# Rescheduling of the ternary weight preparation and of the activation quantisation across the attention units

A Trainium2 kernel in Tile, reviewed for correctness before it was run.

## The reference

~~~python
import numpy as np
import jax
import jax.numpy as jnp
def _softmax(x, axis=-1):
    return jax.nn.softmax(x, axis=axis)
def _gelu(x):
    return jax.nn.gelu(x, approximate=True)
def _silu(x):
    return jax.nn.silu(x)
def _sigmoid(x):
    return jax.nn.sigmoid(x)
def _layernorm(x, axis=-1, eps=1e-05):
    m = jnp.mean(x, axis=axis, keepdims=True)
    v = jnp.var(x, axis=axis, keepdims=True)
    return (x - m) / jnp.sqrt(v + eps)
def _scatter_add(tgt, idx, src, axis=0):
    return tgt.at[idx].add(src)
def _segment_sum(src, seg, n):
    return jax.ops.segment_sum(src, seg, n)
kernel_name = 'mk_decoder_postln_d1_seqx_r4_c090d8'
def setup_inputs(seed: int=0):
    np.random.seed(seed)
    _w = jnp.asarray
    def _rec_inputs():
        import jax
        import jax.numpy as jnp
        _rk = jax.random.key(seed)
        x = -4.161e-06 + 1 * jax.random.normal(jax.random.fold_in(_rk, 1), (4, 512, 512), jnp.float32)
        _lenS = 512 - jax.random.randint(jax.random.fold_in(_rk, 7), (4,), 0, max(1, 512 // 4) + 1, jnp.int32)
        _lenS2 = 64 - jax.random.randint(jax.random.fold_in(_rk, 8), (4,), 0, max(1, 64 // 4) + 1, jnp.int32)
        _ctx_2048P = jax.random.normal(jax.random.fold_in(_rk, 11), (4, 16, 512), jnp.float32)
        _ctx_2048c = jax.random.dirichlet(jax.random.fold_in(_rk, 511), 0.3 * jnp.ones((16,), jnp.float32), (4, 64))
        _ctx_2048t = jnp.einsum('bsk,bkd->bsd', _ctx_2048c, _ctx_2048P)
        _ctx_2048t = _ctx_2048t * jax.lax.rsqrt(jnp.mean(jnp.square(_ctx_2048t)) + 1e-12) * 0.953939
        ctx_2048 = -0.000192764 + 0.999654 * (_ctx_2048t + 0.3 * jax.random.normal(jax.random.fold_in(_rk, 611), (4, 64, 512), jnp.float32))
        return (x, ctx_2048)
    x, ctx_2048 = _rec_inputs()
    def _L0_attn_setup():
        import jax, jax.numpy as jnp
        import numpy as np
        EMBED_DIM = 512
        NUM_HEADS = 32
        HEAD_DIM = EMBED_DIM // NUM_HEADS
        BATCH = 2
        SEQ_LEN = 512
        key = jax.random.key(seed)
        ks = jax.random.split(key, 5)
        scale = 1.0 / np.sqrt(EMBED_DIM)
        x = jax.random.normal(ks[0], (BATCH, SEQ_LEN, EMBED_DIM), dtype=jnp.float32)
        Wq = jax.random.normal(ks[1], (EMBED_DIM, EMBED_DIM), dtype=jnp.float32) * scale
        Wk = jax.random.normal(ks[2], (EMBED_DIM, EMBED_DIM), dtype=jnp.float32) * scale
        Wv = jax.random.normal(ks[3], (EMBED_DIM, EMBED_DIM), dtype=jnp.float32) * scale
        Wo = jax.random.normal(ks[4], (EMBED_DIM, EMBED_DIM), dtype=jnp.float32) * scale
        return {'x': x, 'Wq': Wq, 'Wk': Wk, 'Wv': Wv, 'Wo': Wo}
    _L0_attn_all = _L0_attn_setup()
    _L0_attn_in = {k: v for k, v in _L0_attn_all.items() if k in ('Wq', 'Wk', 'Wv', 'Wo')}
    del _L0_attn_all
    def _L0_xattn_setup():
        import jax, jax.numpy as jnp
        import numpy as np
        FP8_MAX = 448.0
        EPS = 1e-05
        def _fp8_roundtrip(x):
            return x.astype(jnp.float8_e4m3fn).astype(jnp.float32)
        def _div_clamp_fp8(x, scale):
            y = jnp.clip(x.astype(jnp.float32) / scale, -FP8_MAX, FP8_MAX)
            y = y.astype(jnp.bfloat16).astype(jnp.float32)
            return _fp8_roundtrip(y)
        def _ln(x, w, b):
            mu = jnp.mean(x, axis=-1, keepdims=True)
            var = jnp.mean(jnp.square(x - mu), axis=-1, keepdims=True)
            return (x - mu) * jax.lax.rsqrt(var + EPS) * w + b
        def _fp8_linear_pertensor(x, wq, w_scale, in_scale):
            xq = _div_clamp_fp8(x, in_scale)
            return jnp.einsum('bsi,oi->bso', xq * in_scale, wq) * w_scale
        def _gqa(q, k, v):
            scale = 1.0 / np.sqrt(q.shape[-1])
            scores = jnp.einsum('bsghd,btgd->bghst', q, k) * scale
            p = jax.nn.softmax(scores, axis=-1)
            return jnp.einsum('bghst,btgd->bsghd', p, v)
        key = jax.random.key(seed)
        ks = jax.random.split(key, 8)
        B, S, SC, H, NH, G, D = (2, 512, 128, 512, 16, 8, 128)
        def qw(k, out_f, in_f):
            w = jax.random.normal(k, (out_f, in_f), jnp.float32) * 0.02
            sc = jnp.max(jnp.abs(w)) / FP8_MAX
            return (_fp8_roundtrip(w / sc), sc.astype(jnp.float32))
        wq, wq_s = qw(ks[0], NH * D, H)
        wqx, wqx_s = qw(ks[1], NH * D, H)
        wk, wk_s = qw(ks[2], G * D, H)
        wv, wv_s = qw(ks[3], G * D, H)
        wproj, wp_s = qw(ks[4], H, 2 * NH * D)
        return {'hidden_states': jax.random.normal(ks[5], (B, S, H), jnp.float32), 'cond': jax.random.normal(ks[6], (B, SC, H), jnp.float32), 'ln_w': jnp.ones((H,), jnp.float32), 'ln_b': jnp.zeros((H,), jnp.float32), 'wq': wq, 'wq_scale': wq_s, 'q_in_scale': jnp.full((H,), 0.05, jnp.float32), 'wqx': wqx, 'wqx_scale': wqx_s, 'qx_in_scale': jnp.full((H,), 0.05, jnp.float32), 'wk': wk, 'wk_scale': wk_s, 'k_in_scale': jnp.full((H,), 0.05, jnp.float32), 'wv': wv, 'wv_scale': wv_s, 'v_in_scale': jnp.full((H,), 0.05, jnp.float32), 'w_kv_x': jax.random.normal(ks[7], (2 * G * D, H), jnp.float32) * 0.02, 'qln_w': jnp.ones((D,), jnp.float32), 'qln_b': jnp.zeros((D,), jnp.float32), 'kln_w': jnp.ones((D,), jnp.float32), 'kln_b': jnp.zeros((D,), jnp.float32), 'qxln_w': jnp.ones((D,), jnp.float32), 'qxln_b': jnp.zeros((D,), jnp.float32), 'kxln_w': jnp.ones((D,), jnp.float32), 'kxln_b': jnp.zeros((D,), jnp.float32), 'wproj': wproj, 'proj_w_scale': wp_s, 'proj_in_scale': jnp.asarray(0.05, jnp.float32), 'proj_smooth': jnp.full((2 * NH * D,), 0.05, jnp.float32)}
    _L0_xattn_all = _L0_xattn_setup()
    _L0_xattn_in = {k: v for k, v in _L0_xattn_all.items() if k in ('ln_w', 'ln_b', 'wq', 'wq_scale', 'q_in_scale', 'wqx', 'wqx_scale', 'qx_in_scale', 'wk', 'wk_scale', 'k_in_scale', 'wv', 'wv_scale', 'v_in_scale', 'w_kv_x', 'qln_w', 'qln_b', 'kln_w', 'kln_b', 'qxln_w', 'qxln_b', 'kxln_w', 'kxln_b', 'wproj', 'proj_w_scale', 'proj_in_scale', 'proj_smooth')}
    del _L0_xattn_all
    def _L0_ffn_setup():
        import jax, jax.numpy as jnp
        import numpy as np
        EPS = 1e-05
        def _quant_weight(w):
            scale = jnp.clip(jnp.mean(jnp.abs(w)), EPS, None)
            wq = jnp.clip(jnp.round(w / scale), -1.0, 1.0) * scale
            return w + jax.lax.stop_gradient(wq - w)
        def _quant_act(x):
            scale = 127.0 / jnp.clip(jnp.max(jnp.abs(x), axis=-1, keepdims=True), EPS, None)
            xq = jnp.clip(jnp.round(x * scale), -128.0, 127.0) / scale
            return x + jax.lax.stop_gradient(xq - x)
        def bitlinear(x, w):
            return jnp.einsum('btc,oc->bto', _quant_act(x), _quant_weight(w))
        key = jax.random.key(seed)
        k1, k2, k3 = jax.random.split(key, 3)
        B, T, C, F = (2, 1024, 512, 2048)
        x = jax.random.normal(k1, (B, T, C), dtype=jnp.float32)
        w_gate_up = jax.random.normal(k2, (2 * F, C), dtype=jnp.float32) * 0.02
        w_down = jax.random.normal(k3, (C, F), dtype=jnp.float32) * 0.02
        return {'x': x, 'w_gate_up': w_gate_up, 'w_down': w_down}
    _L0_ffn_all = _L0_ffn_setup()
    _L0_ffn_in = {k: v for k, v in _L0_ffn_all.items() if k in ('w_gate_up', 'w_down')}
    del _L0_ffn_all
    return {'x': x, 'ctx_2048': ctx_2048, 'L0_attn_Wq': _L0_attn_in['Wq'], 'L0_attn_Wk': _L0_attn_in['Wk'], 'L0_attn_Wv': _L0_attn_in['Wv'], 'L0_attn_Wo': _L0_attn_in['Wo'], 'L0_xattn_ln_w': _L0_xattn_in['ln_w'], 'L0_xattn_ln_b': _L0_xattn_in['ln_b'], 'L0_xattn_wq': _L0_xattn_in['wq'], 'L0_xattn_wq_scale': _L0_xattn_in['wq_scale'], 'L0_xattn_q_in_scale': _L0_xattn_in['q_in_scale'], 'L0_xattn_wqx': _L0_xattn_in['wqx'], 'L0_xattn_wqx_scale': _L0_xattn_in['wqx_scale'], 'L0_xattn_qx_in_scale': _L0_xattn_in['qx_in_scale'], 'L0_xattn_wk': _L0_xattn_in['wk'], 'L0_xattn_wk_scale': _L0_xattn_in['wk_scale'], 'L0_xattn_k_in_scale': _L0_xattn_in['k_in_scale'], 'L0_xattn_wv': _L0_xattn_in['wv'], 'L0_xattn_wv_scale': _L0_xattn_in['wv_scale'], 'L0_xattn_v_in_scale': _L0_xattn_in['v_in_scale'], 'L0_xattn_w_kv_x': _L0_xattn_in['w_kv_x'], 'L0_xattn_qln_w': _L0_xattn_in['qln_w'], 'L0_xattn_qln_b': _L0_xattn_in['qln_b'], 'L0_xattn_kln_w': _L0_xattn_in['kln_w'], 'L0_xattn_kln_b': _L0_xattn_in['kln_b'], 'L0_xattn_qxln_w': _L0_xattn_in['qxln_w'], 'L0_xattn_qxln_b': _L0_xattn_in['qxln_b'], 'L0_xattn_kxln_w': _L0_xattn_in['kxln_w'], 'L0_xattn_kxln_b': _L0_xattn_in['kxln_b'], 'L0_xattn_wproj': _L0_xattn_in['wproj'], 'L0_xattn_proj_w_scale': _L0_xattn_in['proj_w_scale'], 'L0_xattn_proj_in_scale': _L0_xattn_in['proj_in_scale'], 'L0_xattn_proj_smooth': _L0_xattn_in['proj_smooth'], 'L0_ffn_w_gate_up': _L0_ffn_in['w_gate_up'], 'L0_ffn_w_down': _L0_ffn_in['w_down']}
def reference(x, ctx_2048, L0_attn_Wq, L0_attn_Wk, L0_attn_Wv, L0_attn_Wo, L0_xattn_ln_w, L0_xattn_ln_b, L0_xattn_wq, L0_xattn_wq_scale, L0_xattn_q_in_scale, L0_xattn_wqx, L0_xattn_wqx_scale, L0_xattn_qx_in_scale, L0_xattn_wk, L0_xattn_wk_scale, L0_xattn_k_in_scale, L0_xattn_wv, L0_xattn_wv_scale, L0_xattn_v_in_scale, L0_xattn_w_kv_x, L0_xattn_qln_w, L0_xattn_qln_b, L0_xattn_kln_w, L0_xattn_kln_b, L0_xattn_qxln_w, L0_xattn_qxln_b, L0_xattn_kxln_w, L0_xattn_kxln_b, L0_xattn_wproj, L0_xattn_proj_w_scale, L0_xattn_proj_in_scale, L0_xattn_proj_smooth, L0_ffn_w_gate_up, L0_ffn_w_down):
    import jax
    import jax.numpy as jnp
    def _L0_attn_ref(x, Wq, Wk, Wv, Wo):
        import jax, jax.numpy as jnp
        import numpy as np
        EMBED_DIM = 512
        NUM_HEADS = 32
        HEAD_DIM = EMBED_DIM // NUM_HEADS
        BATCH = 2
        SEQ_LEN = 512
        q = jnp.einsum('bse,ef->bsf', x, Wq)
        k = jnp.einsum('bse,ef->bsf', x, Wk)
        v = jnp.einsum('bse,ef->bsf', x, Wv)
        qT = jnp.swapaxes(q, 1, 2)
        kT = jnp.swapaxes(k, 1, 2)
        vT = jnp.swapaxes(v, 1, 2)
        attn_scores = jnp.einsum('bes,bfs->bef', qT, kT) / np.sqrt(HEAD_DIM)
        attn_weights = jax.nn.softmax(attn_scores, axis=-1)
        attn_output = jnp.einsum('bef,bfs->bes', attn_weights, vT)
        attn_output = jnp.swapaxes(attn_output, 1, 2)
        return jnp.einsum('bse,ef->bsf', attn_output, Wo)
    def _L0_xattn_ref(hidden_states, cond, ln_w, ln_b, wq, wq_scale, q_in_scale, wqx, wqx_scale, qx_in_scale, wk, wk_scale, k_in_scale, wv, wv_scale, v_in_scale, w_kv_x, qln_w, qln_b, kln_w, kln_b, qxln_w, qxln_b, kxln_w, kxln_b, wproj, proj_w_scale, proj_in_scale, proj_smooth):
        import jax, jax.numpy as jnp
        import numpy as np
        FP8_MAX = 448.0
        EPS = 1e-05
        def _fp8_roundtrip(x):
            return x.astype(jnp.float8_e4m3fn).astype(jnp.float32)
        def _div_clamp_fp8(x, scale):
            y = jnp.clip(x.astype(jnp.float32) / scale, -FP8_MAX, FP8_MAX)
            y = y.astype(jnp.bfloat16).astype(jnp.float32)
            return _fp8_roundtrip(y)
        def _ln(x, w, b):
            mu = jnp.mean(x, axis=-1, keepdims=True)
            var = jnp.mean(jnp.square(x - mu), axis=-1, keepdims=True)
            return (x - mu) * jax.lax.rsqrt(var + EPS) * w + b
        def _fp8_linear_pertensor(x, wq, w_scale, in_scale):
            xq = _div_clamp_fp8(x, in_scale)
            return jnp.einsum('bsi,oi->bso', xq * in_scale, wq) * w_scale
        def _gqa(q, k, v):
            scale = 1.0 / np.sqrt(q.shape[-1])
            scores = jnp.einsum('bsghd,btgd->bghst', q, k) * scale
            p = jax.nn.softmax(scores, axis=-1)
            return jnp.einsum('bghst,btgd->bsghd', p, v)
        b, s, _ = hidden_states.shape
        sc = cond.shape[1]
        d = qln_w.shape[0]
        nh = wq.shape[0] // d
        g = wk.shape[0] // d
        hpg = nh // g
        ln_out = _ln(hidden_states, ln_w, ln_b)
        q = _fp8_linear_pertensor(ln_out, wq, wq_scale, q_in_scale).reshape(b, s, g, hpg, d)
        q = _ln(q, qln_w, qln_b)
        k = _fp8_linear_pertensor(ln_out, wk, wk_scale, k_in_scale).reshape(b, s, g, d)
        k = _ln(k, kln_w, kln_b)
        v = _fp8_linear_pertensor(ln_out, wv, wv_scale, v_in_scale).reshape(b, s, g, d)
        core = _gqa(q, k, v).reshape(b, s, nh * d)
        qx = _fp8_linear_pertensor(ln_out, wqx, wqx_scale, qx_in_scale).reshape(b, s, g, hpg, d)
        qx = _ln(qx, qxln_w, qxln_b)
        kvx = jnp.einsum('bsi,oi->bso', cond, w_kv_x)
        kx, vx = jnp.split(kvx, 2, axis=-1)
        kx = _ln(kx.reshape(b, sc, g, d), kxln_w, kxln_b)
        vx = vx.reshape(b, sc, g, d)
        xout = _gqa(qx, kx, vx).reshape(b, s, nh * d)
        cat = jnp.concatenate([core, xout], axis=-1)
        catq = _div_clamp_fp8(cat, proj_smooth)
        return jnp.einsum('bsi,oi->bso', catq, wproj) * (proj_in_scale * proj_w_scale)
    def _L0_ffn_ref(x, w_gate_up, w_down):
        import jax, jax.numpy as jnp
        import numpy as np
        EPS = 1e-05
        def _quant_weight(w):
            scale = jnp.clip(jnp.mean(jnp.abs(w)), EPS, None)
            wq = jnp.clip(jnp.round(w / scale), -1.0, 1.0) * scale
            return w + jax.lax.stop_gradient(wq - w)
        def _quant_act(x):
            scale = 127.0 / jnp.clip(jnp.max(jnp.abs(x), axis=-1, keepdims=True), EPS, None)
            xq = jnp.clip(jnp.round(x * scale), -128.0, 127.0) / scale
            return x + jax.lax.stop_gradient(xq - x)
        def bitlinear(x, w):
            return jnp.einsum('btc,oc->bto', _quant_act(x), _quant_weight(w))
        h = bitlinear(x, w_gate_up)
        a, b = jnp.split(h, 2, axis=-1)
        h = jax.nn.silu(a) * b
        return bitlinear(h, w_down)
    x = _layernorm(x + _L0_attn_ref(x, L0_attn_Wq, L0_attn_Wk, L0_attn_Wv, L0_attn_Wo), axis=-1)
    x = _layernorm(x + _L0_xattn_ref(x, ctx_2048, L0_xattn_ln_w, L0_xattn_ln_b, L0_xattn_wq, L0_xattn_wq_scale, L0_xattn_q_in_scale, L0_xattn_wqx, L0_xattn_wqx_scale, L0_xattn_qx_in_scale, L0_xattn_wk, L0_xattn_wk_scale, L0_xattn_k_in_scale, L0_xattn_wv, L0_xattn_wv_scale, L0_xattn_v_in_scale, L0_xattn_w_kv_x, L0_xattn_qln_w, L0_xattn_qln_b, L0_xattn_kln_w, L0_xattn_kln_b, L0_xattn_qxln_w, L0_xattn_qxln_b, L0_xattn_kxln_w, L0_xattn_kxln_b, L0_xattn_wproj, L0_xattn_proj_w_scale, L0_xattn_proj_in_scale, L0_xattn_proj_smooth), axis=-1)
    x = _layernorm(x + _L0_ffn_ref(x, L0_ffn_w_gate_up, L0_ffn_w_down), axis=-1)
    return x
_drawn_inputs = setup_inputs
def setup_inputs(seed=0):
    import zlib
    import numpy as np
    out = dict(_drawn_inputs(seed))
    spreads = {'L0_xattn_ln_w': (1.0, 0.588),
     'L0_xattn_ln_b': (0.0, 0.1),
     'L0_xattn_q_in_scale': (0.05000000074505806, 0.6),
     'L0_xattn_qx_in_scale': (0.05000000074505806, 0.6),
     'L0_xattn_k_in_scale': (0.05000000074505806, 0.6),
     'L0_xattn_v_in_scale': (0.05000000074505806, 0.6),
     'L0_xattn_qln_w': (1.0, 0.6),
     'L0_xattn_qln_b': (0.0, 0.8),
     'L0_xattn_kln_w': (1.0, 0.6),
     'L0_xattn_kln_b': (0.0, 0.8),
     'L0_xattn_qxln_w': (1.0, 0.6),
     'L0_xattn_qxln_b': (0.0, 0.621),
     'L0_xattn_kxln_w': (1.0, 0.6),
     'L0_xattn_kxln_b': (0.0, 0.8),
     'L0_xattn_proj_smooth': (0.05000000074505806, 0.2)}
    factors = {}
    for name, (base, spread) in spreads.items():
        noise = np.random.default_rng([zlib.crc32(name.encode()), seed]).standard_normal(out[name].shape)
        drawn = base * np.exp(spread * noise) if base else spread * noise
        out[name] = jnp.asarray(drawn.astype(out[name].dtype))
    for name, factor in factors.items():
        out[name] = (out[name] * factor).astype(out[name].dtype)
    return out
~~~

## The kernel before

This version passed the check below.

Parts that the change does not touch are left out, as marked.

~~~python
import math
from contextlib import ExitStack
import concourse.bass as bass
import concourse.tile as tile
from concourse import mybir
from concourse._compat import with_exitstack
from concourse.masks import make_identity
F32 = mybir.dt.float32
BF16 = mybir.dt.bfloat16
I32 = mybir.dt.int32
U16 = mybir.dt.uint16
F32R = mybir.dt.float32r
AF = mybir.ActivationFunctionType
ALU = mybir.AluOpType
AX = mybir.AxisListType
PSUM = bass.MemoryType.PSUM
P = 128
B, S, C = 4, 512, 512
SC = 64
NT = B * S // P
TPB = S // P
KC = C // P
G, HPG, D = 8, 2, 128
NH = G * HPG
F = 2048
FC = F // P
EPS = 1e-5
RND = 1.5 * 2.0**23
LN_W, LN_B = 0, 4
IN_SCALE = 8
SMOOTH = 24
QLN_W, QLN_B, QXLN_W, QXLN_B, KLN_W, KLN_B, KXLN_W, KXLN_B = range(56, 64)
NPAR = 64
WQ_S, WQX_S, WK_S, WV_S, PW_S, PIN_S = range(6)
# ... lines 35 to 53 left out
):
    nc = tc.nc
    sm_scale = 1.0 / math.sqrt(D)
    GP = G // 2
    nc.scalar.preload_act_table_set("natural_log_exp_and_others")
    def pool_in(stack, name, bufs, **kw):
        return stack.enter_context(tc.tile_pool(name=name, bufs=bufs, **kw))
    L, R = dict(side="left", reuse_waits="tile"), dict(side="right", reuse_waits="tile")
# ... lines 62 to 65 left out
    ident = const.tile([P, P], F32, name="ident")
    make_identity(nc, ident)
    nhalf = const.tile([P, 8], F32, name="nhalf")
    nc.vector.memset(nhalf, -0.5)
    x1d = [keep.tile([P, C], F32, name=f"x1d{t}", tag=f"x1d{t}") for t in range(NT)]
    x2d = [keep.tile([P, C], F32, name=f"x2d{t}", tag=f"x2d{t}") for t in range(NT)]
    def load_x(b, src, queue=nc.gpsimd):
        xb = [xres.tile([P, C], F32, name="x", tag="x") for _ in range(TPB)]
# ... lines 74 to 76 left out
    def rstd_of(var, scale=1.0):
        n = var.shape[1]
        y = small.tile([P, n], F32, name="rstd", tag=f"rstd{n}")
# ... lines 80 to 82 left out
    def layernorm(tiles, dsts):
        n = len(tiles)
        st = small.tile([P, n, 6], F32, name="ln_st", tag=f"ln_st{n}")
        mv = small.tile([P, n, 2], F32, name="ln_mv", tag=f"ln_mv{n}")
# ... lines 87 to 97 left out
    par_t = const.tile([P, NPAR], F32, name="par_t")
    scal_t = const.tile([P, 6], F32, name="scal_t")
    inv_t = const.tile([P, SMOOTH + 2 * NH - IN_SCALE], F32, name="inv_t")
    psc_t = const.tile([P, 1], F32, name="psc_t")
    lsc_t = const.tile([P, 16], F32, name="lsc_t")
    qp_t = const.tile([P, 4], F32, name="qp_t")
    mag_t = const.tile([P, 48], F32, name="mag_t")
    tsc_t = const.tile([P, 2], F32, name="tsc_t")
    tinv_t = const.tile([P, 2], F32, name="tinv_t")
    rest_t = const.tile([P, 4 * G], F32, name="rest_t")
    flag_t = const.tile([P, 1], I32, name="flag_t")
    nrnd = const.tile([P, 1], F32, name="nrnd")
    nc.vector.memset(nrnd, -RND)
    ones = const.tile([P, P], F32, name="ones")
    nc.vector.memset(ones, 1.0)
    ident_h = const.tile([P, P], BF16, name="ident_h")
# ... lines 114 to 125 left out
    def fp8_quant(dst, parts, n):
        y = fqp.tile([P, n * S], BF16, name="fq_y", bufs=4)
        m = fqp.tile([P, n * S], BF16, name="fq_m")
# ... lines 129 to 135 left out
    def quantise_steps(xb, ps_pool, tag):
        qa, xh, lns = {}, [], []
        def normalise():
            xh.extend(hat.tile([P, C], F32, name="xh", tag="hat") for _ in range(TPB))
            layernorm(xb, xh)
        def turn(c):
            pt = ps_pool.tile([P, 4, P], F32, name="pt", tag=tag)
            for i in range(TPB):
                nc.tensor.transpose(pt[:, i, :], xh[i][:, c * P : (c + 1) * P], ident)
            ln = lnp.tile([P, S], F32, name="lnT")
# ... lines 146 to 148 left out
            )
            lns.append(ln)
        def quantise(w, c0):
            if c0 == 0:
                qa[w] = quants.tile([P, KC, S], F32R, name="qa", tag="qa")
# ... lines 154 to 161 left out
    wl_d = {
        (gp, w, c): keep.tile([P, 2, C], F32, name="wl_d", tag=f"wl{gp}_{w}_{c}")
        for gp in range(GP) for w in range(3) for c in range(KC)
    }
    wb_d = [keep.tile([P, 8, C], BF16, name="wb_d", tag=f"wb{gp}") for gp in range(GP)]
    kx_d = {(pr, g): keep.tile([P, P], F32, name="kx_d", tag=f"kx{pr}_{g}") for pr in range(2) for g in range(G)}
    vx_d = {(pr, g): keep.tile([P, D], F32, name="vx_d", tag=f"vx{pr}_{g}") for pr in range(2) for g in range(G)}
# ... lines 169 to 175 left out
    w_q, w_k, w_vT, w_o = (wA.tile([P, KC, C], F32, name=n, tag=n) for n in ("wq1", "wk1", "wvT", "wo1"))
# ... lines 177 to 189 left out
    def act(name):
        return actA.tile([P, 4, C], F32, name=name, tag="act")
    def product(lhs, rhs, done, n=C):
        ps = psA.tile([P, C], F32, name="psA_", tag="psA")
# ... lines 194 to 196 left out
    class Feature:
# ... lines 198 to 208 left out
        def mirror(self, r):
            if r:
                pt = psAt.tile([P, 4, P], F32, name="ptA", tag="ptA")
# ... lines 212 to 216 left out
        def turn(self, i):
            if i == 0:
                self.xT = act("xT")
            pt = psAt.tile([P, 4, P], F32, name="ptA", tag="ptA")
# ... lines 221 to 231 left out
        def scores(self):
            self.a = act("a1")
            def softmax(e, ps):
                nm = small.tile([P, 1], F32, name="nm")
                rs = small.tile([P, 1], F32, name="rsum")
# ... lines 237 to 266 left out
    def prepare_linear(gp, w, c):
        gs = slice(2 * gp, 2 * gp + 2)
        r = prep.tile([P, 4, D], F32, name="wr", bufs=6)
        if w < 2:
# ... lines 271 to 278 left out
        mean = small.tile([P, m], F32, name="w_mean", tag=f"w_mean{m}")
# ... lines 280 to 284 left out
        d = prep.tile([P, 2, C], F32R, name="wd")
        for j, n, k in ((0, 4, w),) if w < 2 else ((0, 2, 2), (2, 2, 3)):
# ... lines 287 to 289 left out
            )
        nc.sync.dma_start(wl_d[gp, w, c], d.bitcast(F32))
    def prepare_proj(g, j):
        r = prep.tile([P, C], F32, name="wr", bufs=6)
        nc.sync.dma_start(r, wproj[g, :, j, :])
        yield
        d = prep.tile([P, C], BF16, name="wb")
# ... lines 297 to 301 left out
    def load_context(g):
        wkv.append(prep.tile([P, KC, 2 * D], F32, name="wkv"))
        nc.gpsimd.dma_start(wkv[-1], wkvx[g])
    def prepare_context(g):
# ... lines 306 to 308 left out
        for pr in range(2):
            ps = psA.tile([P, C], F32, name="psA_", tag="psA")
# ... lines 311 to 315 left out
            st = small.tile([P, 6], F32, name="kx_st")
            mv = small.tile([P, 2], F32, name="kx_mv")
# ... lines 318 to 320 left out
            kv = prep.tile([P, 2, D], F32, name="kv", bufs=4)
            nc.vector.tensor_scalar(kv[:, 0, :], ps[:, :D], mv[:, 0:1], y, ALU.subtract, ALU.mult)
            nc.vector.tensor_copy(kv[:, 1, :], ps[:, D : 2 * D])
            nc.sync.dma_start(vx_d[pr, g], kv[:, 1, :])
            turned.append((pr, g, kv))
    def turn_context():
        pt = psAt.tile([P, 4, P], F32, name="ptA", tag="ptA")
        for j, (pr, g, kv) in enumerate(turned):
            nc.tensor.transpose(pt[:, j, :], kv[:, 0, :], ident)
        kT = prep.tile([P, 4, P], F32, name="kxT", bufs=1)
        n = len(turned)
        nc.scalar.activation(
            kT[:, :n, :], pt[:, :n, :], AF.Identity,
# ... lines 334 to 338 left out
    def ternary_mean(w, n, j, i, at):
        r = prep.tile([P, C], F32, name="wr", bufs=6)
# ... lines 341 to 344 left out
    side_jobs = []
    for gp in range(GP):
        side_jobs += [lambda gp=gp, w=w, c=c: prepare_linear(gp, w, c) for w in (2, 0, 1) for c in range(KC)]
        side_jobs += [lambda g=2 * gp + j // 4, j=j % 4: prepare_proj(g, j) for j in range(8)]
    sums = [lambda j=j, i=i: ternary_mean(wgu, 8, j, i, 4 * j + i) for j in range(8) for i in range(4)]
    sums += [lambda j=j, i=i: ternary_mean(wdn, 4, j, i, 32 + 4 * j + i) for j in range(4) for i in range(4)]
    steps = []
    open_jobs = {0: [], 1: []}
    def advance(k, jobs, lag):
        begun = open_jobs[k]
        if jobs:
            begun.append(jobs.pop(0)())
            next(begun[-1])
        if len(begun) > lag or (begun and not jobs):
            for _ in begun.pop(0):
                pass
    done = [0]
    def run(part, extra=()):
        extra = list(extra)
        for _ in part:
            done[0] += 1
            if extra:
# ... lines 367 to 379 left out
    for w, src in ((w_vr, wv1), (w_k, wk1), (w_q, wq1)):
        nc.sync.dma_start(w, src.rearrange("(c p) f -> p c f", p=P))
    fa.append(Feature(1, nc.sync))
    nc.sync.dma_start(w_o, wo1.rearrange("(c p) f -> p c f", p=P))
    derive_params()
    ctT = []
    for pr in range(2):
        t = prep.tile([P, KC, 2, SC], F32, name="cT", tag=f"cT{pr}", bufs=1)
        nc.sync.dma_start(t, ctxT[pr, :, :, :, :SC])
        ctT.append(t.rearrange("p c b t -> p c (b t)"))
    load_context(0)
    load_context(1)
    def turn_wv(c):
        pt = psAt.tile([P, 4, P], F32, name="ptA", tag="ptA")
# ... lines 394 to 402 left out
    for b in range(B):
# ... lines 404 to 420 left out
        if b + 2 < B:
            fa.append(Feature(b + 2))
        if nxt:
            run(nxt.scores())
# ... lines 425 to 434 left out
    for j, (lo, hi, count) in enumerate(((0, 32, 2 * F * C), (32, 48, F * C))):
        tot = small.tile([P, 1], F32, name="t_tot")
        nc.vector.tensor_reduce(tot, mag_t[:, lo:hi], AX.X, ALU.add)
        pm = psA.tile([P, C], F32, name="psA_", tag="psA")
# ... lines 439 to 441 left out
    tot = small.tile([P, 1], F32, name="t_tot")
    nc.vector.tensor_reduce(tot, rest_t, AX.X, ALU.add)
    pm = psA.tile([P, C], F32, name="psA_", tag="psA")
# ... lines 445 to 468 left out
    class Later:
# ... lines 470 to 474 left out
        def run(self, room):
            for e in list(self.todo):
                due, ready, cost, f = e
                if ready <= self.slot and (room > 0 or due <= self.slot):
                    self.todo.remove(e)
                    room -= cost
# ... lines 481 to 488 left out
    def statistics():
        while fresh:
            unit, w, i, ps = fresh.pop(0)
            n = 2 if w == 2 else 4
            stt = small.tile([P, n, 3], F32, name="qk_st", tag=f"qk_st{n}")
            for j in range(n // 2):
# ... lines 495 to 497 left out
                )
            unscaled.append((unit, w, n, ps, rstd_of(stt[:, :, 2], 1.0 / D)))
    def scale():
        while unscaled:
            unit, w, n, ps, y = unscaled.pop(0)
            xn = (hat if n == 4 else hatk).tile([P, n, D], F32, name="xn", tag="hat")
# ... lines 504 to 506 left out
            )
            unit.xn[w].append(xn)
    def flush():
        statistics()
# ... lines 511 to 518 left out
    def round_later(y, dst, due):
        n = y.shape[1]
        m = fqp.tile([P, n], BF16, name="fq_m")
# ... lines 522 to 529 left out
    class Unit:
        def __init__(self, u):
            self.b, self.gp = divmod(u, GP)
            self.xn = {0: [], 1: [], 2: []}
            self.qT, self.qxT, self.kT = [], [], []
# ... lines 535 to 537 left out
        def load_linear(self, w):
            ws = [wts.tile([P, 2, C], F32R, name="wl", tag="wl") for _ in range(KC)]
            for c in range(KC):
                nc.sync.dma_start(ws[c].bitcast(F32), wl_d[self.gp, w, c])
            return ws
        def linear(self, w, i):
# ... lines 544 to 549 left out
            ps = ps_mm.tile([P, C], F32, name="pl", tag="mm")
            for a, at, n in ((2, 0, 256), (3, 256, 256)) if w == 2 else ((w, 0, C),):
                for c in range(KC):
                    for k in range(2):
                        nc.tensor.matmul(
                            ps[:, at : at + n], lhsT=self.qa[a][:, c, ts],
                            rhs=self.ws[c][:, k, at : at + n],
                            start=(c == 0 and k == 0), stop=(c == KC - 1 and k == 1),
                        )
            fresh.append((self, w, i, ps))
            if w == 2:
                def copy():
                    self.val.append(vals.tile([P, 2 * D], F32, name="val"))
                    nc.scalar.copy(self.val[i], ps[:, 2 * D :])
                early.append(copy)
        def turn(self, w, j):
            dst, (name, n) = (self.qT, self.qxT, self.kT)[w], turned_as[w]
# ... lines 567 to 570 left out
            pt = ps_t.tile([P, 4, P], F32, name="pt", tag="pt")
            for i in range(TPB):
                nc.tensor.transpose(pt[:, i, :], self.xn[w][i][:, j, :], ident)
            def copy():
                t = qkp.tile([P, S], F32, name=name, tag=name, bufs=n)
                nc.scalar.activation(
                    t, pt.rearrange("p i s -> p (i s)"), AF.Identity, scale=sc, bias=bi
                )
                dst.append(t)
            early.append(copy)
        def score(self, h, i):
            self.ps = ps_s.tile([P, S], F32, name="ps", tag="pt")
# ... lines 583 to 586 left out
            self.nm = small.tile([P, 1], F32, name="nm")
            nc.vector.tensor_reduce(self.nm, self.ps, AX.X, ALU.max, negate=True)
        def exponents(self):
            self.p = prob.tile([P, S], F32, name="p", tag="p")
            self.rs = small.tile([P, 1], F32, name="rsum")
# ... lines 592 to 595 left out
        def turn_score(self, i, p):
            if i == 0:
                self.pT = probT.tile([P, TPB, S], F32, name="pT")
            pt = ps_t.tile([P, 4, P], F32, name="pt", tag="pt")
            transpose4(pt, p, ident)
            nc.scalar.copy(self.pT[:, :, i * P : (i + 1) * P], pt)
        def value(self, h):
            po = ps_mm.tile([P, S], F32, name="po", tag="mm")
            j = h // 2
            for c in range(TPB):
# ... lines 606 to 608 left out
                )
            early.append(lambda: self.finish(0, j, h % 2, po))
        def finish(self, half, j, h, po):
            if h == 0:
                self.half[half] = fqp.tile([P, 2 * S], BF16, name="fq_y", bufs=4)
            y = self.half[half]
            inv = head_inv(half * NH + (2 * self.gp + j) * HPG + h)
            nc.scalar.activation(y[:, h * S : (h + 1) * S], po, AF.Copy, scale=inv)
            if h == 1:
                q = catq.tile([P, 2, S], BF16 if parts == 1 else F32R, name="cq")
                round_later(y, q.rearrange("p h s -> p (h s)"), 1)
                self.cq[j, half] = q
        def load_context(self, j):
            g = 2 * self.gp + j
            pr, bh = self.b // 2, (self.b % 2) * SC
            self.kx[j] = cross.tile([P, SC], F32, name="kxT")
            nc.sync.dma_start(self.kx[j], kx_d[pr, g][:, bh : bh + SC])
            self.vx[j] = cross.tile([P, D], F32, name="vx")
            for h in range(HPG):
                nc.sync.dma_start(self.vx[j][h * SC : (h + 1) * SC, :], vx_d[pr, g][bh : bh + SC, :])
        def context_scores(self, j):
            ps = ps_s.tile([P, TPB, HPG, SC], F32, name="psx", tag="pt")
            for i in range(TPB):
                for h in range(HPG):
                    nc.tensor.matmul(
                        ps[:, i, h, :], lhsT=self.qxT[2 * j + h][:, i * P : (i + 1) * P],
                        rhs=self.kx[j], start=True, stop=True,
                    )
            mx = small.tile([P, TPB * HPG], F32, name="mx")
            rs = small.tile([P, TPB * HPG], F32, name="rsx")
            ps3 = ps.rearrange("p i h t -> p (i h) t")
            wide = lambda t: t.unsqueeze(2).broadcast_to([P, TPB * HPG, SC])
            def exponents():
                p3 = self.p3 = prob.tile([P, TPB * HPG, SC], F32, name="p3", tag="p3", bufs=1)
                nc.vector.tensor_tensor(p3, ps3, wide(mx), ALU.subtract)
                nc.scalar.activation(p3, p3, AF.Exp)
            def quotients():
                nc.vector.reciprocal(rs, rs)
                nc.gpsimd.tensor_tensor(self.p3, self.p3, wide(rs), ALU.mult)
            later.add(1, 1, 0.7, lambda: nc.vector.tensor_reduce(mx, ps3, AX.X, ALU.max))
            later.add(1, 1, 0.7, exponents)
            later.add(2, 2, 0.7, lambda: nc.vector.tensor_reduce(rs, self.p3, AX.X, ALU.add))
            later.add(2, 2, 0.2, quotients)
        def context_turn(self):
            pt = ps_t.tile([P, 4, P], F32, name="pt", tag="pt")
            transpose4(pt, self.p3.rearrange("p a t -> p (a t)"), ident)
            def copy():
                self.pxT = cross.tile([P, S], F32, name="pxT", bufs=1)
                nc.scalar.copy(self.pxT, pt.rearrange("p i s -> p (i s)"))
            early.append(copy)
        def context_values(self, j):
            for h in range(HPG):
                po = ps_mm.tile([P, S], F32, name="po", tag="mm")
                hs = slice(h * SC, (h + 1) * SC)
                nc.tensor.matmul(po, lhsT=self.vx[j][hs, :], rhs=self.pxT[hs, :], start=True, stop=True)
                early.append(lambda h=h, po=po: self.finish(1, j, h, po))
        def load_out(self, pairs=()):
            if parts == 1:
                wb = wpp.tile([P, 8, C], BF16, name="wb", tag="wp")
                nc.sync.dma_start(wb, wb_d[self.gp])
                self.wp = [(wb[:, k, :],) for k in range(8)]
                return
            self.wp = [None] * 8
            for k in (4 * j + 2 * half + h for j, half in pairs for h in range(HPG)):
                r = wpp.tile([P, C], F32, name="wr", tag="wr", bufs=1)
                nc.sync.dma_start(r, wproj[2 * self.gp + k // 4, :, k % 4, :])
                w = wpp.tile([P, 2, C], F32R, name="wp", tag="wp")
                nc.scalar.copy(w[:, 0, :], r)
                nc.vector.tensor_tensor(w[:, 1, :], r, w[:, 0, :].bitcast(F32), ALU.subtract)
                self.wp[k] = w[:, 0, :], w[:, 1, :]
        def out(self, i, pairs, first=True, last=True):
            if first:
                self.pp[i] = ps_mm.tile([P, C], F32, name="pp", tag="mm")
            pp = self.pp[i]
            terms = [
                (self.cq[j, half][:, h, i * P : (i + 1) * P], w)
                for j, half in pairs for h in range(HPG) for w in self.wp[4 * j + 2 * half + h]
            ]
            for n, (q, w) in enumerate(terms):
                nc.tensor.matmul(
                    pp, lhsT=q, rhs=w, start=(first and n == 0), stop=(last and n == len(terms) - 1)
                )
            if not last:
                return
            done = self.gp == GP - 1 and pairs[-1] == (1, 0)
            xb = xbs[self.b]
            if i == 0 and done:
                self.ln = [small.tile([P, TPB, k], F32, name=f"x_ln{k}", tag=f"x_ln{k}") for k in (6, 2)]
            def add():
                nc.vector.scalar_tensor_tensor(xb[i], pp, psc_t, xb[i], ALU.mult, ALU.add)
                if done:
                    later.add(0, 2, 0.9, lambda: ln_statistics(xb[i], i, *self.ln))
                if done and i == TPB - 1:
                    later.add(0, 2, 0.0, lambda: ln_apply(self.ln[1], xb, xb, store))
            def store(t):
                nc.sync.dma_start(x2d[self.b * TPB + t], xb[t])
            later.add(1, 1, 0.8, add)
    def ln_statistics(t, i, st6, mv):
        nc.vector.bn_stats(st6[:, i, :], t)
        nc.vector.bn_aggr(mv[:, i, :], st6[:, i, :])
    def ln_apply(mv, src, dst, then):
        y = rstd_of(mv[:, :, 1])
        def apply(t):
            nc.vector.tensor_scalar(
                dst[t], src[t], mv[:, t, 0:1], y[:, t : t + 1], ALU.subtract, ALU.mult
            )
            then(t)
        for t in range(TPB):
            later.add(1, 3, 0.6, lambda t=t: apply(t))
    PAIRS = (0, 0), (0, 1), (1, 1), (1, 0)
    class Inputs:
        def __init__(self, b):
            xb = xbs[b] = load_x(b, lambda t: x1d[t], nc.sync)
            self.qa = qas[b] = {}
            self.lns = [None] * KC
            self.xh = xh = [hat.tile([P, C], F32, name="xh", tag="hat") for _ in range(TPB)]
            ln = [small.tile([P, TPB, k], F32, name=f"x_ln{k}", tag=f"x_ln{k}") for k in (6, 2)]
            for i in range(TPB):
                later.add(1, 2, 0.9, lambda i=i: ln_statistics(xb[i], i, *ln))
            later.add(1, 2, 0.0, lambda: ln_apply(ln[1], xb, xh, lambda t: None))
        def turn(self, c):
            pt = ps_t.tile([P, 4, P], F32, name="pt", tag="pt")
            for i in range(TPB):
                nc.tensor.transpose(pt[:, i, :], self.xh[i][:, c * P : (c + 1) * P], ident)
            def copy():
                ln = self.lns[c] = lnp.tile([P, S], F32, name="lnT")
                nc.scalar.activation(
                    ln, pt.rearrange("p i s -> p (i s)"), AF.Identity,
                    scale=par_t[:, LN_W + c : LN_W + c + 1], bias=par_t[:, LN_B + c : LN_B + c + 1],
                )
            early.append(copy)
        def quantise(self, w, c0):
            def begin():
                if c0 == 0:
                    self.qa[w] = quants.tile([P, KC, S], F32R, name="qa", tag="qa")
                y = fqp.tile([P, 2 * S], BF16, name="fq_y", bufs=4)
                for j in range(2):
                    col = 4 * w + c0 + j
                    nc.scalar.activation(
                        y[:, j * S : (j + 1) * S], self.lns[c0 + j], AF.Copy,
                        scale=inv_t[:, col : col + 1],
                    )
                round_later(y, self.qa[w][:, c0 : c0 + 2, :].rearrange("p c s -> p (c s)"), 1)
            early.append(begin)
    gu, dn = [], []
    ternary = [(wgu, j, 0) for j in range(8)] + [(wdn, j, 1) for j in range(4)]
    tern_d = [keep.tile([P, 4 * C], BF16, name="tern_d", tag=f"tern{k}") for k in range(12)]
    def prepare_ternary(k, part):
        src, j, mean = ternary[k]
        cols = slice(part * C, (part + 1) * C)
        r = raws.tile([P, C], F32, name="raw")
        nc.sync.dma_start(r, src[j][:, cols])
        def last():
            nc.vector.tensor_scalar(r, r, -1.0, RND, ALU.max, ALU.add)
            early.append(finish)
        def finish():
            t = raws.tile([P, C], BF16, name="tern")
            nc.scalar.activation(t, r, AF.Identity, bias=nrnd)
            nc.sync.dma_start(tern_d[k][:, cols], t)
        later.add(1, 2, 0.3, lambda: nc.vector.tensor_scalar(
            r, r, tinv_t[:, mean : mean + 1], 1.0, ALU.mult, ALU.min))
        later.add(2, 3, 0.3, last)
    NU = B * GP
    xbs = {0: load_x(0, lambda t: x1d[t])}
    qas = {0: qa}
    units = {0: Unit(0)}
    inputs_of = {}
    in_slots = ExitStack()
    in_slots.enter_context(tc.manual_schedule(engines={
        mybir.EngineType.DVE, mybir.EngineType.Activation, mybir.EngineType.Pool}))
    def warm(*pieces):
        run_early()
        scale()
        for f, *a in pieces:
            f(*a)
        statistics()
        later.run(1)
        later.slot += 1
    me = units[0]
    for i in range(TPB):
        warm((me.linear, 2, i))
    for i in range(TPB):
        warm((me.linear, 0, i))
    for i, (w, j) in enumerate(((2, 0), (2, 1), (0, 0), (0, 1))):
        warm((me.linear, 1, i), (me.turn, w, j))
    warm((me.turn, 0, 2))
    def plan(u):
        me, last, nxt = units[u], units.get(u - 1), units.get(u + 1)
        pl = {s: [] for s in range(16)}
        def add(s, f, *a):
            pl[s].append(lambda: f(*a))
        if nxt:
            for s, w, i in LINEARS:
                add(s, nxt.linear, w, i)
        add(0, me.turn, 0, 3)
        for j in range(4):
            add(1 + j, me.turn, 1, j)
        if nxt:
            for s, w, j in TURNS:
                add(s, nxt.turn, w, j)
        for j, (l, a, t, v) in enumerate(CONTEXT):
            add(l, me.load_context, j)
            add(a, me.context_scores, j)
            add(t, me.context_turn)
            add(v, me.context_values, j)
        if last:
            add(1, last.load_out)
            last.pp = {}
            for i, s in enumerate(OUT):
                add(s, last.out, i, PAIRS)
        if 2 <= u < 14:
            for part in range(4):
                add(4 * part, prepare_ternary, u - 2, part)
        b = me.b + 1
        if me.gp == GP - 2 and b < B:
            add(0, lambda: inputs_of.update({b: Inputs(b)}))
            for c in range(KC):
                add(5 + c, lambda c=c: inputs_of[b].turn(c))
            quants_at = ((8, 2, 0), (9, 2, 2), (10, 3, 0), (12, 3, 2), (13, 0, 0), (14, 0, 2))
        elif me.gp == GP - 1 and b < B:
            quants_at = ((1, 1, 0), (3, 1, 2))
        else:
            quants_at = ()
        for s, w, c in quants_at:
            add(s, lambda w=w, c=c: inputs_of[b].quantise(w, c))
        return pl
    LINEARS = (
        (0, 2, 0), (1, 2, 1), (3, 2, 2), (5, 2, 3), (7, 0, 0), (8, 0, 1), (9, 0, 2), (11, 0, 3),
        (12, 1, 0), (13, 1, 1), (13, 1, 2), (15, 1, 3),
    )
    TURNS = (9, 2, 0), (10, 2, 1), (13, 0, 0), (14, 0, 1), (15, 0, 2)
    CONTEXT = (1, 4, 8, 9), (6, 8, 12, 13)
    OUT = 5, 7, 9, 11
    scored = []
    heads = []
    for u in range(NU):
        if u + 1 < NU:
            units[u + 1] = Unit(u + 1)
        me = units[u]
        pl = plan(u)
        for s in range(16):
            h, i = divmod(s, TPB)
            run_early()
            me.score(h, i)
            scale()
            if i == 2 and heads:
                me.exponents()
                m, k = heads.pop(0)
                m.value(k)
            if len(scored) == 2:
                m, *k = scored.pop(0)
                m.turn_score(*k)
            if i != 2 or u + h == 0:
                me.exponents()
            scored.append((me, i, me.p))
            if i == TPB - 1:
                heads.append((me, h))
            for f in pl[s]:
                f()
            later.run(0.9)
            me.quotients()
            statistics()
            later.run(0.9)
            later.slot += 1
            if u == NU - 1 and s == 0:
                right.close()
                right = ctx.enter_context(ExitStack())
                wf = pool_in(ctx, "wf", 1, **R)
                for k in range(12):
                    t = wf.tile([P, 4 * C], BF16, name=f"tern_{k}", tag=f"tern_{k}")
                    nc.sync.dma_start(t, tern_d[k])
                    (gu if k < 8 else dn).append(t)
    me = units[NU - 1]
    me.pp = {}
    me.load_out()
    run_early()
    for m, *k in scored:
        m.turn_score(*k)
    later.run(9)
    me.value(3)
    for i in range(3):
        me.out(i, PAIRS[:3], True, False)
    later.slot += 1
    for _ in range(3):
        run_early()
        later.run(9)
        later.slot += 1
    for i in range(TPB):
        if i == 3:
            me.out(i, PAIRS)
        else:
            me.out(i, PAIRS[3:], False, True)
    flush()
    in_slots.close()
    right.close()
    st.close()
    inputs.close()
    def feed_forward():
        with ExitStack() as st:
            pool = lambda name, bufs, **kw: st.enter_context(tc.tile_pool(name=name, bufs=bufs, **kw))
            act = pool("act", 3, reuse_waits="tile")
            ps_h = pool("ps_h", 4, space=PSUM)
            ps_f = pool("ps_f", 3, space=PSUM)
            ps_d = pool("ps_d", 1, space=PSUM)
            def int8_rows(src, n, name, w_scale):
                sc = small.tile([P, 1], F32, name=f"{name}_sc")
                inv = small.tile([P, 1], F32, name=f"{name}_inv")
                ds = small.tile([P, 1], F32, name=f"{name}_ds")
                nc.vector.tensor_reduce(sc, src, AX.X, ALU.max, apply_absolute_value=True)
                nc.vector.tensor_scalar(sc, sc, EPS, 1.0 / 127.0, ALU.max, ALU.mult)
                nc.vector.reciprocal(inv, sc)
                nc.vector.tensor_tensor(ds, sc, w_scale, ALU.mult)
                xi = act.tile([P, n], BF16, name=f"{name}_i")
                r = src if n > C else act.tile([P, n], F32, name=f"{name}_r")
                for c in range(0, n, 2 * C):
                    cs = slice(c, min(c + 2 * C, n))
                    nc.gpsimd.tensor_scalar(r[:, cs], src[:, cs], inv, RND, ALU.mult, ALU.add)
                    nc.gpsimd.tensor_scalar(xi[:, cs], r[:, cs], 1.0, -RND, ALU.mult, ALU.add)
                return xi, ds
            class Token:
                def __init__(self, t):
                    self.t = t
                    self.x = xres.tile([P, C], F32, name="x", tag="x")
                    nc.sync.dma_start(self.x, x2d[t])
                    self.xi, self.ds = int8_rows(self.x, C, "xi", tsc_t[:, 0:1])
                def turn_in(self):
                    pt = ps_f.tile([P, 4, P], BF16, name="ptf")
                    transpose4(pt, self.xi, ident_h)
                    self.xiT = act.tile([P, KC, P], BF16, name="xiT")
                    nc.scalar.copy(self.xiT, pt)
                    self.h = act.tile([P, F], F32, name="h")
                def up(self, j):
                    pg = ps_h.tile([P, C], F32, name="pg", tag="ph")
                    pu = ps_h.tile([P, C], F32, name="pu", tag="ph")
                    for ps, w in ((pg, gu[2 * j]), (pu, gu[2 * j + 1])):
                        for c in range(KC):
                            nc.tensor.matmul(
                                ps, lhsT=self.xiT[:, c, :], rhs=w[:, c * C : (c + 1) * C],
                                start=(c == 0), stop=(c == KC - 1),
                            )
                    hj = self.h[:, j * C : (j + 1) * C]
                    nc.scalar.activation(hj, pg, AF.Silu, scale=self.ds)
                    nc.vector.scalar_tensor_tensor(hj, pu, self.ds, hj, ALU.mult, ALU.mult)
                    if j == 3:
                        self.hi, self.ds2 = int8_rows(self.h, F, "hi", tsc_t[:, 1:2])
                        self.hiT = []
                def turn_mid(self, j):
                    pt = ps_f.tile([P, 4, P], BF16, name="ptf")
                    transpose4(pt, self.hi[:, j * C : (j + 1) * C], ident_h)
                    ht = act.tile([P, 4, P], BF16, name="hiT", bufs=8)
                    nc.scalar.copy(ht, pt)
                    self.hiT.append(ht)
                def down(self):
                    pd = ps_d.tile([P, C], F32, name="pd", tag="pd")
                    for f in range(FC):
                        nc.tensor.matmul(
                            pd, lhsT=self.hiT[f // 4][:, f % 4, :],
                            rhs=dn[f // 4][:, (f % 4) * C : (f % 4 + 1) * C],
                            start=(f == 0), stop=(f == FC - 1),
                        )
                    nc.vector.scalar_tensor_tensor(self.x, pd, self.ds2, self.x, ALU.mult, ALU.add)
                    layernorm([self.x], [self.x])
                    nc.sync.dma_start(out[self.t * P : (self.t + 1) * P, :], self.x)
            toks = [Token(t) for t in range(3)]
            toks[0].turn_in()
            for t in range(NT + 2):
                me = toks[t] if t < NT else None
                back = toks[t - 2] if t >= 2 else None
                for j in range(4):
                    if me:
                        me.up(j)
                    if j == 1 and t + 1 < NT:
                        toks[t + 1].turn_in()
                    if back:
                        back.turn_mid(j)
                if t + 3 < NT:
                    toks.append(Token(t + 3))
                if back:
                    back.down()
    feed_forward()
    in_order.close()
    rest = nc.values_load(flag_t[0:1, 0:1], min_val=0, max_val=1)
    with tc.If(rest > 0):
        st = ExitStack()
        parts = 2
        turned_as = {0: ("qT", 4), 1: ("qxT", 4), 2: ("kT", 2)}
        open_inputs(st, st, 4)
        open_attention(st, st, 4, 4, 2, 1, 2, 2, False)
        for b in range(B):
            new = Inputs(b)
            flush()
            for c in range(KC):
                new.turn(c)
                flush()
            for w in range(4):
                for c in (0, 2):
                    new.quantise(w, c)
                    flush()
            for gp in range(GP):
                me = Unit(b * GP + gp)
                me.pp = {}
                for w in (2, 0, 1):
                    for i in range(TPB):
                        me.linear(w, i)
                        flush()
                    for j in range(2 if w == 2 else 4):
                        me.turn(w, j)
                        flush()
                for j in range(2):
                    for h in (2 * j, 2 * j + 1):
                        for i in range(TPB):
                            me.score(h, i)
                            me.exponents()
                            me.quotients()
                            me.turn_score(i, me.p)
                        me.value(h)
                        flush()
                    me.load_context(j)
                    me.context_scores(j)
                    flush()
                    me.context_turn()
                    flush()
# ... lines 1031 to 1086 left out
def kernel(**inputs):
# ... lines 1088 to 1091 left out
    args = [
        nc.dram_tensor(name, v.shape, mybir.dt.from_np(v.dtype), kind="ExternalInput").ap()
        for name, v in arrays.items()
    ]
    args.append(nc.dram_tensor("out_0_dram", (B * S, C), F32, kind="ExternalOutput").ap())
# ... lines 1097 to 1101 left out
~~~

## The change

The change evens out the side work in the 16 attention units. Units with `gp == GP - 2` that have a next batch already carry its layernorm and most of its quantisation; the twelve ternary weight blocks move to the twelve units with another `gp`, numbered through a `prepared` list. The quantise steps are spread more widely: one step of `w = 0` moves to the following unit, and the two steps of `w = 1` start later, still ahead of the linears that read them.

~~~diff
--- before.py
+++ after.py
@@ -815,24 +815,26 @@
             add(1, last.load_out)
             last.pp = {}
             for i, s in enumerate(OUT):
                 add(s, last.out, i, PAIRS)
-        if 2 <= u < 14:
+        if me.gp != GP - 2 and len(prepared) < 12:
             for part in range(4):
-                add(4 * part, prepare_ternary, u - 2, part)
+                add(4 * part, prepare_ternary, len(prepared), part)
+            prepared.append(u)
         b = me.b + 1
         if me.gp == GP - 2 and b < B:
             add(0, lambda: inputs_of.update({b: Inputs(b)}))
             for c in range(KC):
                 add(5 + c, lambda c=c: inputs_of[b].turn(c))
-            quants_at = ((8, 2, 0), (9, 2, 2), (10, 3, 0), (12, 3, 2), (13, 0, 0), (14, 0, 2))
+            quants_at = ((7, 2, 0), (9, 2, 2), (11, 3, 0), (13, 3, 2), (15, 0, 0))
         elif me.gp == GP - 1 and b < B:
-            quants_at = ((1, 1, 0), (3, 1, 2))
+            quants_at = ((1, 0, 2), (4, 1, 0), (8, 1, 2))
         else:
             quants_at = ()
         for s, w, c in quants_at:
             add(s, lambda w=w, c=c: inputs_of[b].quantise(w, c))
         return pl
+    prepared = []
     LINEARS = (
         (0, 2, 0), (1, 2, 1), (3, 2, 2), (5, 2, 3), (7, 0, 0), (8, 0, 1), (9, 0, 2), (11, 0, 3),
         (12, 1, 0), (13, 1, 1), (13, 1, 2), (15, 1, 3),
     )
~~~

## The check

The check is the build for the chip, then a run in the instruction-level simulator with its race detector on. The run must end, and the outputs must be finite and agree with the reference within bounds. The ways it can end:

A. it passes
B. a data race: two accesses to the same memory (SBUF, PSUM or DRAM) that nothing orders, a PSUM bank conflict among them
C. a semaphore race: a wait that different increments can meet, or an increment or clear that is not ordered with a wait and can change what the wait sees
D. deadlock or hang: instructions wait on each other for ever, whether the build finds the cycle, the simulator stops, or the run times out
E. NaN or inf turns up in an output or on the way
F. wrong values: finite, but they differ from the reference by more than the check allows
G. a read of memory that was never written or still holds another tile's data, or an access out of bounds
H. the build refuses the kernel: no space, an operand or instruction that the hardware rules do not allow, or a check of the builder such as low-precision accumulation
I. the chip stops the program with an error

## The review, before the run

**Which unit prepares which block.** `GP = G // 2 = 4` and `NU = 16`. `me.gp != GP - 2` excludes u = 2, 6, 10 and 14. The remaining units are 0, 1, 3, 4, 5, 7, 8, 9, 11, 12, 13 and 15, exactly twelve. `len(prepared)` is passed by value to `add`, so there is no late-binding fault. Blocks 0 to 10 fall on u = 0 to 13, and block 11 falls on u = 15. The old rule `2 <= u < 14` ended at u = 13.

**tern_d, writer against reader.** The consumer is unchanged. Under `if u == NU - 1 and s == 0:` it loads all twelve blocks with `nc.sync.dma_start(t, tern_d[k])`, each a full `[P, 4 * C]`.

For k = 11 the trace in u = 15 runs as follows:
- At s = 0, `prepare_ternary(11, 0)` only loads `r` and queues work. The first step is ready one slot later and `last` two slots later. `finish`, which holds the only write `nc.sync.dma_start(tern_d[k][:, cols], t)`, runs from `early` in the slot after that, about s = 3.
- At the end of s = 0, the whole of `tern_d[11]` is read.
- Parts 1 to 3 are issued at s = 4, 8 and 12, so their writes come at about s = 7, 11 and 15.

All four column blocks of `tern_d[11]` are therefore written after their only read. Tile derives dependencies from program order. It can make these writes wait for the read, but it cannot move the read behind them. `tern_d[11]` has its own tag (`tern{k}`) and no earlier write.

The loaded tile becomes `dn[3]`. `down` uses it for f = 12 to 15 in every token, so no output row escapes. Bad contents cannot be masked.

**raws after the close.** The same branch runs `right.close()` at s = 0 of u = 15, yet `raws.tile(...)` is called again at s = 4, 8 and 12, and in `finish`. The opening of `raws` is not shown. If it lives on `right`, these are allocations from a closed pool and the builder may stop there. The old schedule never touched `raws` after u = 13.

**tinv_t at u = 0.** Preparation now starts two units earlier. The `mag_t` reductions that feed the ternary scales stand before the unit loop, so this looks safe.

**Quantise deadlines.** `linear(2, 0)` for the next batch runs at s = 0 of the `GP - 1` unit and needs `qa[2]` and `qa[3]`.
- The last step for it is now `(13, 3, 2)`. `begin` runs at s = 14, leaving the `later` runs of s = 14 and s = 15. The old `(12, 3, 2)` had one slot more. With `round_later(..., 1)` due one slot on, this should just fit, but the body is not shown.
- The second half of `qa[0]` is queued at s = 1 of the following unit, with its reader at s = 7. Safe.
- `qa[1]` gets its second half at s = 8, so `begin` runs at s = 9, and its reader is at s = 12. Safe.
- Reuse of `quants` slots: `qa[1]` is now first written later than before, which gives the old tile more time. Safe.
- `lns[2]` and `lns[3]` are now held into the next unit for `w = 0`; they were already held there for `w = 1`. Safe.

**PSUM and semaphores.** No new PSUM tile is added and no explicit semaphore is used. Dtypes, shapes and rounding are as before.

**Least trusted place.** It is the load of `tern_d[11]` at u = 15, s = 0, before any write to it. The builder could refuse the read or find a slot cycle, or NaN could be reported further on. The fault itself is a read of memory that was never written.

Chances: A 0.03, B 0.03, C 0.01, D 0.07, E 0.20, F 0.02, G 0.49, H 0.14, I 0.01.

Forecast: G

## The result

The version read memory that it had not written, or went out of bounds.

~~~text
RuntimeError: Attempt to read data for sbuf tensor qa_5021 (id: 952) accessed memory that's potentially conflicting with
  - qa_1420 (line 153, id: 250)
~~~

## The repair

A later version passed the same check. Against the failing version:

~~~diff
--- before.py
+++ after.py
@@ -810,28 +810,28 @@
             add(l, me.load_context, j)
             add(a, me.context_scores, j)
             add(t, me.context_turn)
             add(v, me.context_values, j)
         if last:
             add(1, last.load_out)
             last.pp = {}
             for i, s in enumerate(OUT):
                 add(s, last.out, i, PAIRS)
-        if me.gp != GP - 2 and len(prepared) < 12:
+        if not (me.gp == GP - 2 and me.b + 1 < B) and len(prepared) < 12:
             for part in range(4):
                 add(4 * part, prepare_ternary, len(prepared), part)
             prepared.append(u)
         b = me.b + 1
         if me.gp == GP - 2 and b < B:
             add(0, lambda: inputs_of.update({b: Inputs(b)}))
             for c in range(KC):
                 add(5 + c, lambda c=c: inputs_of[b].turn(c))
-            quants_at = ((7, 2, 0), (9, 2, 2), (11, 3, 0), (13, 3, 2), (15, 0, 0))
+            quants_at = ((6, 2, 0), (8, 2, 2), (10, 3, 0), (12, 3, 2), (14, 0, 0))
         elif me.gp == GP - 1 and b < B:
             quants_at = ((1, 0, 2), (4, 1, 0), (8, 1, 2))
         else:
             quants_at = ()
         for s, w, c in quants_at:
             add(s, lambda w=w, c=c: inputs_of[b].quantise(w, c))
         return pl
     prepared = []
     LINEARS = (
~~~

## Which parts matter

Each of these was run through the same check:

- only the part of the repair at lines 819 to 819 (from `if me.gp != GP - 2 and len(prepared) < 12:`) of the failing version: read memory that it had not written, or went out of bounds, as before
- only the part of the repair at lines 828 to 828 (from `quants_at = ((7, 2, 0), (9, 2, 2), (11, 3, 0), (13, 3, 2), (15, 0, 0))`) of the failing version: produced NaN or inf ("NonfiniteError: tern_d_2598 has 262144 nan elements, 100%")

## Why

The first fault is in the quantisation schedule, on the line `quants_at = ((7, 2, 0), (9, 2, 2), (11, 3, 0), (13, 3, 2), (15, 0, 0))`.

The message names two `qa` tiles. `qa_1420` comes from line 153, `qa[w] = quants.tile(...)` in `quantise_steps`, so it belongs to the first batch. `qa_5021` was read while some of the bytes read still belonged to that older tile.

The reader is `nxt.linear`. In a unit with `gp == GP - 1`, `nxt` is unit `gp = 0` of the next batch. `LINEARS` begins with `(0, 2, 0)`, and `linear` with `w == 2` multiplies all four `c` of `self.qa[2]` and `self.qa[3]`.

Count slots from the start of the `GP - 2` unit, so that this read falls in slot 16. Every write of `qa[2]` and `qa[3]` must stand earlier in code order. Otherwise Tile sees a write after a read and has nothing for the read to wait on.

The last piece is `(13, 3, 2)`. At slot 13 it only does `early.append(begin)`. `begin` runs in `run_early()` of slot 14, fills `y`, and hands the rounding into `qa[3][:, 2:4, :]` to `round_later`. That leaves the `later.run(0.9)` calls of slots 14 and 15, and `run_early()` of slot 16 for whatever they put in `early`. A `later` piece first run in slot 16 is too late, because `for f in pl[s]: f()` calls the linear before either `later.run` of that slot.

The earlier schedule had `(12, 3, 2)`, one slot sooner, and passed. By the read in slot 16, `qa[3]` has probably taken its slot through the write of its first half from `(11, 3, 0)`. Its second half would still count as the older tile's bytes, which fits the message.

The runs of parts decide the line. With the repair at line 819 alone, the check still reported a bad read. With the repair at line 828 alone, the `qa` message was gone. The repaired list has `(12, 3, 2)` again, which puts the write before the read in code order, so it is a cure. The other four entries also move one slot earlier. By the count their readers had room already: for example, `(15, 0, 0)` feeds `linear(0, 0)` in slot 23. No run separates them.

The version also holds a second fault, hidden behind the first. Excluding u = 2, 6, 10 and 14 leaves exactly twelve units, so block 11 falls on u = 15. At s = 0 of that unit, `nc.sync.dma_start(t, tern_d[k])` already loads all twelve blocks. None of block 11's four writes stands before the load.

The run with only line 828 repaired shows it: "NonfiniteError: tern_d_2598 has 262144 nan elements, 100%". That count is 128 × 2048, one whole `[P, 4 * C]` tile.

The repaired condition, `not (me.gp == GP - 2 and me.b + 1 < B)`, admits u = 14, and block 11 lands there. Its last part starts at s = 12, and `last` is due by s = 15. `finish` then runs at the latest in `run_early()` at s = 0 of u = 15, before the load. This is also a cure, but not of the message first reported. The whole repair needs both lines.

Several things stay open. The bodies of `round_later` and `Later.add` are left out, so the exact slot of the last rounding step is inferred. The message gives neither the `w` of `qa_5021` nor the unit. The first `GP - 1` unit, u = 3, is the likely place.

## On a chip

By the code, yes: the late rounding is ordered after the matmul that needed it, so on a chip that matmul would take whatever the earlier tile left in the slot and probably give finite wrong values; nothing in the printed code would report it. `tern_d[11]` would likewise be loaded before its writes, with whatever that DRAM then held. This rests on the code order; neither was run on a chip.

## The review in hindsight

The letter was right, but for a read that was not the first to fail. The review put its G on `tern_d[11]`. That fault is real, yet it sits at u = 15, and the run with only line 828 repaired reports it as NaN, which is letter E.

The failing read was examined and passed over: "With `round_later(..., 1)` due one slot on, this should just fit, but the body is not shown." The left-out body cannot be held against it. What it assumed was that a chain with one slot less than a passing schedule still fits.

Printed code gave reason for doubt. `begin` runs a slot after it is queued, and `for f in pl[s]` stands before both `later.run(0.9)` calls, so any `later` piece slipping into slot 16 follows the linear. `prepare_ternary` shows `later` chains whose steps are due two and three slots on. With the slack unknown, this entry deserved a sizeable chance of its own, and its first reader, at u = 3, comes twelve units earlier than the load of `tern_d[11]`.

The count of twelve units, and the finding that no write of `tern_d[11]` precedes its load, were right.

## What to carry to other kernels

In a hand-made slot schedule, count every deferred stage from the call that queues it to the last write, and compare that with the place of the first reader in code order, including what runs first inside the shared slot. Treat a deferred step queued later by even one slot as unproven when the deferred body cannot be read, because Tile orders by code order and a late write becomes a write after the read. When work is renumbered over other trips, place the last item and look for its consumer. Two such faults can hide one behind the other, so a repair of the first reported one may only uncover the next.
